# A change to a kernel

A Trainium2 kernel in raw Bass. Each change is traced through the code before it is run; then its result is given, and at the end why.

## The inputs

From the reference program:

~~~python
kernel_name = 'mk_flamingo_gated_d1_seqx_r2_539c44'
~~~

The reference program's inputs, by name, type and shape:

~~~text
x: float32 [16, 256, 2048]
ctx_4096: float32 [16, 256, 2048]
g_xattn: float32 [1]
g_ffn: float32 [1]
L0_xattn_Wq: float32 [256, 256]
L0_xattn_bq: float32 [256]
L0_xattn_Wk: float32 [256, 256]
L0_xattn_bk: float32 [256]
L0_xattn_Wv: float32 [256, 256]
L0_xattn_bv: float32 [256]
L0_xattn_Wo: float32 [256, 256]
L0_xattn_bo: float32 [256]
L0_ffn_router_weight: float32 [64, 2048]
L0_ffn_router_bias: float32 [64]
L0_ffn_expert_bias: float32 [64, 2048]
~~~

## The kernel

This version passes the check below. Parts that the changes do not touch are left out, as marked.

~~~python
from contextlib import ExitStack
import concourse.bass as bass
from concourse import mybir
F32 = mybir.dt.float32
F32R = mybir.dt.float32r
BF16 = mybir.dt.bfloat16
F16 = mybir.dt.float16
I32 = mybir.dt.int32
ALU = mybir.AluOpType
ACT = mybir.ActivationFunctionType
AX = mybir.AxisListType.X
P = 128
SUB = 32
HPG = 4
WINDOW = 16
LEFT = WINDOW // 2
KEYS = 48
CHUNK = 512
NB = CHUNK // SUB
HALF = NB // 2
UNITS = 4
EPS = 1e-5
NEG = -1e30
RSQRT_SEED = 0x5F3759DF
SCORE_SLOTS = 4
TOP = 2.0 ** 15
BLKS = NB + 1
WIN = CHUNK + SUB
def gated_window_attention_and_router(nc, x, ctx, g_xattn, g_ffn, wqT, bq, wkT, bk, wvT, bv, woT, bo,
                                      wrT, rbias, experts, out):
    B, C, T = x.shape
    G = C // P
    NCH = T // CHUNK
    N = B * NCH
    E = wrT.shape[1]
    TB = CHUNK // P
    HD = C // 8
    SCALE = float(HD) ** -0.5
    assert HD == SUB and G == 2 and NCH == 4 and HPG * HD == P and B % 2 == 0
    with ExitStack() as stack:
        def sb(name, shape, dt=F32):
            return stack.enter_context(nc.sbuf_tensor(name, shape, dt))
        def bank(name):
            return stack.enter_context(nc.psum_tensor(name, [P, 512], F32))
        def sem(name):
            return stack.enter_context(nc.semaphore(name))
# ... lines 47 to 52 left out
        c_sq = sb("c_sq", [P, G, CHUNK])
# ... lines 54 to 63 left out
        bias_o = sb("bo_col", [P, G])
# ... lines 65 to 75 left out
        x1 = [sb(f"x1_{i}", [P, G, T]) for i in range(2)]
        x1_t = sb("x1_t", [P, G, TB, P])
        wr = sb("wr", [P, T // P, E])
        ex_hi = sb("ex_hi", [2 * E, T], F32R)
        ex_lo = sb("ex_lo", [E + 2, T], F32R)
        ident = sb("ident", [P, P])
        ident_b = sb("ident_b", [P, P], BF16)
        all_ones = sb("all_ones", [P, P])
# ... lines 84 to 87 left out
        gate_a = sb("gate_a", [P, 1])
        gate_f = sb("gate_f", [P, 1])
        sq = sb("sq", [P, 2, NCH])
# ... lines 91 to 131 left out
        ps_r = bank("ps_r")
        def pair(name):
            return [sem(f"{name}{g}") for g in range(G)]
# ... lines 135 to 140 left out
        r_ld = sem("r_ld")
        sq0_ld = [sem(f"sq0_ld{i}") for i in range(NCH)]
        sq_ld = sem("sq_ld")
# ... lines 144 to 146 left out
        gate_rdy = sem("gate_rdy")
        woh_rdy = sem("woh_rdy")
        wol_rdy = sem("wol_rdy")
        sum_mm = sem("sum_mm")
        sum_rdy = sem("sum_rdy")
        sq_rdy = sem("sq_rdy")
# ... lines 153 to 162 left out
        ex_rdy = sem("ex_rdy")
# ... lines 164 to 217 left out
        def done(per, b, c, off, i):
            return b * (per * NCH) + (per * (c + off) + i + 1)
        def nth(b, c, off):
            return done(1, b, c, off, 0)
        def live(b, c, off):
            return 0 <= NCH * b + c + off < N
        def final(b, g, j):
            return (b + 1) * (NCH * G) + NCH * g + j + 1
        def finishing(b, c):
            return c >= 2 and seq(b - 1)
        def seq(b):
            return 0 <= b < B
        def need(eng, s, value):
            if value > 0:
                eng.wait_ge(s, value)
        def walk(step):
            for n in range(-2, N + NCH):
                step(n // NCH, n % NCH, (n // NCH) % 2)
        def place(c, off):
            return (c + off) % NCH, (c + off) // NCH
        def parity(c, off, par):
            return (par + (c + off) // NCH) % 2
        def cols(ch):
            return slice(ch * CHUNK, (ch + 1) * CHUNK)
        def head(h):
            return slice(SUB * h, SUB * (h + 1))
        def part(words, k):
            v = words.bitcast(F16)
            axes = " ".join(f"a{i}" for i in range(len(v.shape) - 1))
            return v.rearrange(f"{axes} (n k) -> {axes} n k", k=2)[..., k]
        OWN = slice(LEFT, LEFT + CHUNK)
        block = stack.enter_context(nc.Block())
        @block.sync
        def _(sp):
# ... lines 252 to 255 left out
            for ch in range(NCH):
                sp.dma_start(x1[0][:, :, cols(ch)],
                             ctx[0, :, cols(ch)].rearrange("(g p) t -> p g t", g=G)).then_inc(sq0_ld[ch], 16)
            sp.dma_start(wq_raw[:], wqT.rearrange("(g p) o -> p g o", g=G)).then_inc(w_ld, 16)
            sp.dma_start(att[:, :, 0:C], woT.rearrange("(g p) o -> p g o", g=G)).then_inc(w_ld, 16)
            sp.dma_start(bias_q[:], bq).then_inc(w_ld, 16)
            sp.dma_start(bias_o[:], bo).then_inc(w_ld, 16)
            sp.dma_start(gates[:, 0:1], g_xattn.partition_broadcast(P)).then_inc(w_ld, 16)
            sp.dma_start(gates[:, 1:2], g_ffn.partition_broadcast(P)).then_inc(w_ld, 16)
            sp.dma_start(c_in[:], ctx[0, :, cols(0)].rearrange("(g p) t -> p g t", g=G)).then_inc(ctx_in, 16)
            for ch in range(NCH):
                sp.dma_start(x_in[:, :, cols(ch)],
                             x[0, :, cols(ch)].rearrange("(g p) t -> p g t", g=G)).then_inc(x_ld[ch], 16)
            sp.dma_start(c_sq[:], ctx[1, :, cols(0)].rearrange("(g p) t -> p g t", g=G)).then_inc(sq_ld, 16)
            sp.dma_start(rb[:], rbias.partition_broadcast(P)).then_inc(r_ld, 16)
            sp.dma_start(wr[:], wrT.rearrange("(n p) e -> p n e", p=P)).then_inc(r_ld, 16)
            for half in range(2):
                sp.dma_start(x1[1][half * E:(half + 1) * E, 0, :], experts).then_inc(r_ld, 16)
            sp.wait_ge(sq_rdy, NCH + 1)
            sp.dma_start(c_sq[:], ctx[1, :, cols(1)].rearrange("(g p) t -> p g t", g=G)).then_inc(sq_ld, 16)
            def step(b, c, par):
                if live(b, c, 0):
                    turned, freed = nth(b, c, 0), nth(b, c, -1)
                    for g in range(G):
                        need(sp, vt_rdy[g], turned)
                        need(sp, av_mm[g], freed)
                        for h in range(HPG):
                            sp.dma_start(v_diag[head(h), g, :, head(h)],
                                         v_turn[head(h), g].rearrange("p (j d) -> p j d", d=SUB)).then_inc(vd_ld[g], 16)
                if live(b, c, 3) and live(b, c, 2):
                    ch, db = place(c, 3)
                    rows_in = ctx[b + db, :, cols(ch)].rearrange("(g p) t -> p g t", g=G)
                    need(sp, cl_rdy, nth(b, c, 2))
                    sp.dma_start(c_in[:], rows_in).then_inc(ctx_in, 16)
                if live(b, c, 8):
                    ch, db = place(c, 8)
                    rows_in = ctx[b + db, :, cols(ch)].rearrange("(g p) t -> p g t", g=G)
                    need(sp, sq_rdy, nth(b, c, 7))
                    sp.dma_start(c_sq[:], rows_in).then_inc(sq_ld, 16)
                if live(b, c, 0):
                    rows_in = x[b, :, cols(c)].rearrange("(g p) t -> p g t", g=G)
                    for g in range(G):
                        need(sp, x1_rdy[g], nth(b, c, -1))
                    sp.dma_start(x_res[:], rows_in).then_inc(res_in, 16)
                if live(b, c, 5) and live(b, c, 1):
                    ch, db = place(c, 5)
                    rows_in = x[b + db, :, cols(ch)].rearrange("(g p) t -> p g t", g=G)
                    need(sp, xl_rdy, nth(b, c, 1))
                    sp.dma_start(x_in[:, :, cols(ch)], rows_in).then_inc(x_ld[ch], 16)
                if finishing(b, c):
                    g = c - 2
                    rows_out = out[b - 1, g * P:(g + 1) * P, :]
                    need(sp, fin_rdy, final(b - 1, g, NCH - 1))
                    sp.dma_start(rows_out, x1[1 - par][:, g, :]).then_inc(out_st[g], 16)
            walk(step)
            for g in range(G):
                sp.wait_ge(out_st[g], 16 * (B + 1))
            sp.wait_ge(kv_ld, 16 * 4)
            sp.wait_ge(w_ld, 16 * 6)
            sp.wait_ge(r_ld, 16 * 4)
        @block.gpsimd
        def _(pool):
            pool.memset(ident[:], 0.0).then_inc(consts, 1)
            pool.memset(ident_b[:], 0.0).then_inc(consts, 1)
            pool.memset(mask[:], 0.0).then_inc(consts, 1)
            pool.memset(all_ones[:], 1.0).then_inc(consts, 1)
            pool.wait_ge(consts, 4)
            pool.affine_select(out=ident[:], in_=ident[:], compare_op=ALU.not_equal, fill=1.0, base=0,
# ... lines 324 to 327 left out
            for h in range(HPG):
                m = mask[head(h)]
                pool.affine_select(out=m, in_=m, compare_op=ALU.is_ge, fill=NEG, base=0,
                                   pattern=[[0, HALF], [1, KEYS]], channel_multiplier=-1).then_inc(consts, 1)
                pool.wait_ge(consts, 7 + 2 * h)
                pool.affine_select(out=m, in_=m, compare_op=ALU.is_ge, fill=NEG, base=WINDOW - 1,
                                   pattern=[[0, HALF], [-1, KEYS]], channel_multiplier=1).then_inc(consts, 1)
                pool.wait_ge(consts, 8 + 2 * h)
            pool.memset(prob[:], 0.0).then_inc(zeros, 1)
            pool.wait_ge(zeros, 2)
            pool.memset(ex_lo[E:E + 2, :].bitcast(F32), 1.0).then_inc(consts, 1)
            pool.wait_ge(consts, 15)
            def step(b, c, par):
                def halo(off):
                    ch, _ = place(c, off)
                    here = kv_win[(c + off) % 2][:].rearrange("p k g t -> p (k g) t")
                    there = kv_win[(c + off + 1) % 2][:].rearrange("p k g t -> p (k g) t")
                    if live(b, c, off + 1):
                        for g in range(G):
                            need(pool, kh_rdy[g], nth(b, c, off + 1))
                            need(pool, vl_rdy[g], nth(b, c, off + 1))
                        pool.tensor_tensor(pool_pad[:], ident[:, 0:1], ident[:, 0:1], ALU.mult)
                    if live(b, c, off) and ch < 3:
                        pool.tensor_copy(here[:, :, LEFT + CHUNK:], there[:, :, LEFT:SUB]).then_inc(halo_r, 1)
                    if live(b, c, off) and ch == 3:
                        pool.memset(here[:, :, LEFT + CHUNK:], 0.0).then_inc(halo_r, 1)
                    if live(b, c, off + 1) and ch < 3:
                        pool.tensor_copy(there[:, :, 0:LEFT], here[:, :, CHUNK:CHUNK + LEFT]).then_inc(halo_l, 1)
                    if live(b, c, off + 1) and ch == 3:
                        pool.memset(there[:, :, 0:LEFT], 0.0).then_inc(halo_l, 1)
                def attention_low(g):
                    need(pool, ah_rdy[g], nth(b, c, -1))
                    pool.tensor_tensor(att_lo[:, g], att[:, g], att_hi[:, g], ALU.subtract).then_inc(al_rdy[g], 1)
                def context_low():
                    need(pool, ch_rdy, nth(b, c, 2))
                    pool.tensor_tensor(c_lo[:], c_in[:], c_hi[:], ALU.subtract).then_inc(cl_rdy, 1)
                def x_low():
                    ch, _ = place(c, 1)
                    need(pool, xh_rdy, nth(b, c, 1))
                    pool.tensor_tensor(x_lo[:], x_in[:, :, cols(ch)], x_hi[:], ALU.subtract).then_inc(xl_rdy, 1)
                def residual(g):
                    ch, _ = place(c, -1)
                    rows = x1[parity(c, -1, par)][:, g, cols(ch)]
                    need(pool, ob_rdy[g], nth(b, c, -1))
                    need(pool, res_in, nth(b, c, -1) * 16)
                    pool.tensor_tensor(rows, rows, x_res[:, g], ALU.add).then_inc(x1_rdy[g], 1)
                def normalise(u):
                    need(pool, iv_rdy, done(UNITS, b, c, 0, u))
                    pool.tensor_tensor(score[:, u], score[:, u],
                                       p_inv[:, u, :].unsqueeze(2).to_broadcast([P, HALF, KEYS]),
                                       ALU.mult).then_inc(pm_rdy, 1)
                def low(u):
                    need(pool, ph_rdy, done(UNITS, b, c, 0, u))
                    pool.tensor_tensor(part(prob[:, u % 2], 1)[:, :, 0:KEYS], score[:, u],
                                       part(prob[:, u % 2], 0)[:, :, 0:KEYS], ALU.subtract).then_inc(pl_rdy, 1)
                def experts_split():
                    pool.wait_ge(r_ld, 16 * 4)
                    staged = x1[1][:, 0, :]
                    pool.tensor_copy(ex_hi[:], staged).then_inc(ex_rdy, 1)
                    pool.wait_ge(ex_rdy, 1)
                    pool.tensor_tensor(ex_lo[0:E], staged[0:E], ex_hi[0:E], ALU.subtract).then_inc(ex_rdy, 1)
                now, before = live(b, c, 0), live(b, c, -1)
                if live(b, c, 2):
                    context_low()
                if before:
                    attention_low(0)
                    attention_low(1)
                if now:
                    normalise(0)
                if live(b, c, 1):
                    x_low()
                if now:
                    low(0)
                    normalise(1)
                if before:
                    residual(0)
                    residual(1)
                if now:
                    normalise(2)
                    low(1)
                    normalise(3)
                    low(2)
                if live(b, c, 1) or live(b, c, 2):
                    halo(1)
                if now:
                    low(3)
                if b == -1 and c == 3:
                    experts_split()
            walk(step)
        @block.scalar
        def _(act):
            act.wait_ge(kv_ld, 16 * 4)
            act.activation(wkv_hi[:, 0], wkv_raw[:, 0], ACT.Copy).then_inc(wkh_rdy, 1)
            act.activation(x1_t[:, 0], wkv_raw[:, 1].rearrange("p g (k t) -> p (g k) t", t=P), ACT.Square,
                           accum_out=w_sq[:, 0:1]).then_inc(wsq_rdy, 1)
            act.activation(score[:, 0, 0, 0:G], bias_kv[:, 1], ACT.Square, accum_out=w_sq[:, 1:2]).then_inc(wsq_rdy, 1)
            for ch in range(NCH):
                rows = x1[0][:, :, cols(ch)]
                act.wait_ge(sq0_ld[ch], 16)
                act.activation(rows, rows, ACT.Square, accum_out=sq[:, 0, ch:ch + 1]).then_inc(sq_rdy, 1)
            def scale_weights(b, q):
                act.activation(wkv_hi[:, 1], wkv_raw[:, 1], ACT.Copy, scale=v_scale[q][:]).then_inc(wvh_rdy, 1)
            act.wait_ge(sc_step, 4)
            scale_weights(0, 0)
            act.wait_ge(zeros, 2)
            act.wait_ge(sc_rdy, 1)
            def first_queries():
                act.wait_ge(w_ld, 16 * 6)
                act.activation(gate_a[:], gates[:, 0:1], ACT.Tanh).then_inc(gate_rdy, 1)
                act.activation(gate_f[:], gates[:, 1:2], ACT.Tanh).then_inc(gate_rdy, 1)
                act.wait_ge(gate_rdy, 3)
                act.activation(wo_hi[:], att[:, :, 0:C], ACT.Copy).then_inc(woh_rdy, 1)
                act.wait_ge(ln1_rdy, 1)
                for g in range(G):
                    act.activation(wq_hi[:, g], wq_raw[:, g], ACT.Copy, scale=rs_in[:, g:g + 1]).then_inc(wqh_rdy, 1)
                act.wait_ge(sq_ld, 16)
                act.activation(c_sq[:], c_sq[:], ACT.Square, accum_out=sq[:, 1, 0:1]).then_inc(sq_rdy, 1)
            def step(b, c, par):
                def keys_high(g, off):
                    need(act, k_mm[g], nth(b, c, off))
                    need(act, s_mm, done(UNITS, b, c, off - 2, UNITS - 1))
                    need(act, halo_l, nth(b, c, off - 1))
                    act.activation(kv_win[(c + off) % 2][:, 0, g, OWN], ps_j[g][:], ACT.Identity,
                                   bias=bias_kv[:, 0, g:g + 1]).then_inc(kh_rdy[g], 1)
                def values_high(g):
                    need(act, v_mm[g], nth(b, c, 2))
                    need(act, vt_rdy[g], nth(b, c, 0))
                    need(act, halo_l, nth(b, c, 1))
                    act.activation(part(kv_win[c % 2][:, 1, g, OWN], 0), ps_j[g][:], ACT.Identity,
                                   bias=v_bias[parity(c, 2, par)][:, g:g + 1]).then_inc(vh_rdy[g], 1)
                def queries_high(g, off):
                    need(act, q_mm[g], nth(b, c, off))
                    need(act, s_mm, done(UNITS, b, c, off - 1, 2 * g + 1))
                    act.activation(q_col[:, g], ps_s[g][:], ACT.Identity,
                                   bias=bias_q[:, g:g + 1]).then_inc(qh_rdy[g], 1)
                def attention(g):
                    need(act, av_mm[g], nth(b, c, -1))
                    need(act, al_rdy[g], nth(b, c, -2))
                    act.activation(att[:, g], ps_a[g][:], ACT.Copy,
                                   scale=v_unscale[parity(c, -1, par)][:]).then_inc(ae_rdy[g], 1)
                def attention_high(g):
                    need(act, ae_rdy[g], nth(b, c, -1))
                    for i in range(G):
                        need(act, o_mm[i], nth(b, c, -2))
                    act.activation(att_hi[:, g], att[:, g], ACT.Copy).then_inc(ah_rdy[g], 1)
                def copy_rows(g, off):
                    need(act, t_mm[g], nth(b, c, off))
                    need(act, r_mm, nth(b, c, off - 1))
                    act.activation(x1_t[:, g], ps_t[:].rearrange("p (k t) -> p k t", k=TB), ACT.Copy).then_inc(xt_rdy[g], 1)
                def context_high():
                    need(act, ctx_in, nth(b, c, 2) * 16)
                    for g in range(G):
                        need(act, k_mm[g], nth(b, c, 1))
                    need(act, cl_rdy, nth(b, c, 1))
                    act.activation(c_hi[:], c_in[:], ACT.Copy).then_inc(ch_rdy, 1)
                def centre():
                    ch, db = place(c, 1)
                    need(act, x_ld[ch], (b + db + 1) * 16)
                    need(act, ln1_rdy, b + db + 1)
                    for g in range(G):
                        act.activation(x_in[:, g, cols(ch)], x_in[:, g, cols(ch)], ACT.Identity,
                                       bias=neg_mean_in[:, g:g + 1]).then_inc(xc_rdy, 1)
                def x_high():
                    ch, _ = place(c, 1)
                    need(act, xc_rdy, done(2, b, c, 1, 1))
                    for g in range(G):
                        need(act, q_mm[g], nth(b, c, 0))
                    act.activation(x_hi[:], x_in[:, :, cols(ch)], ACT.Copy).then_inc(xh_rdy, 1)
                def exponent(u):
                    need(act, sh_rdy, done(UNITS, b, c, 0, u))
                    act.activation(score[:, u], score[:, u], ACT.Exp, scale=SCALE).then_inc(e_rdy, 1)
                def high(u):
                    need(act, pm_rdy, done(UNITS, b, c, 0, u))
                    need(act, pt_rdy, done(UNITS, b, c, 0, u - 2))
                    act.activation(part(prob[:, u % 2], 0)[:, :, 0:KEYS], score[:, u], ACT.Copy).then_inc(ph_rdy, 1)
                def context_square():
                    need(act, sq_ld, nth(b, c, 7) * 16 - 64)
                    if c == 1:
                        need(act, sq_mm, b + 1)
                    at = (c + 3) % NCH
                    act.activation(c_sq[:], c_sq[:], ACT.Square,
                                   accum_out=sq[:, parity(c, 7, par), at:at + 1]).then_inc(sq_rdy, 1)
                def output_bias(g):
                    ch, _ = place(c, -1)
                    buf = x1[parity(c, -1, par)]
                    need(act, o_mm[g], nth(b, c, -1))
                    if ch == 0:
                        need(act, out_st[g], b * 16)
                    act.activation(buf[:, g, cols(ch)], ps_j[g][:], ACT.Identity,
                                   bias=bias_o[:, g:g + 1]).then_inc(ob_rdy[g], 1)
                now, before = live(b, c, 0), live(b, c, -1)
                if live(b, c, -2):
                    copy_rows(0, -2)
                if live(b, c, 7) and not (b == -1 and c == 2):
                    context_square()
                if live(b, c, 2):
                    context_high()
                if now:
                    queries_high(1, 0)
                if live(b, c, -2):
                    copy_rows(1, -2)
                if before:
                    attention(0)
                if c == 2 and seq(b + 1) and now:
                    need(act, sc_rdy, b + 2)
                    for g in range(G):
                        need(act, v_mm[g], nth(b, c, 1))
                    scale_weights(b + 1, 1 - par)
                if c == 2 and seq(b - 1):
                    need(act, wt_mm, b)
# ... lines 538 to 543 left out
                    attention_high(1)
                if now:
                    exponent(0)
                if c == 3 and seq(b + 1) and now:
                    need(act, ln1_rdy, b + 2)
                    for g in range(G):
                        need(act, q_mm[g], nth(b, c, 0))
                    for g in range(G):
                        act.activation(wq_hi[:, g], wq_raw[:, g], ACT.Copy, scale=rs_in[:, g:g + 1]).then_inc(wqh_rdy, 1)
                if live(b, c, 1):
                    centre()
                    x_high()
                if now:
                    exponent(1)
                    exponent(2)
                if before:
                    output_bias(0)
                if now:
                    high(0)
                if before:
                    output_bias(1)
                if c == 1 and seq(b - 1):
                    need(act, lg_rdy, b * G)
                    for g in range(G):
                        for j in range(2):
                            act.activation(lg[:, g, j], lg[:, g, j], ACT.Exp, bias=neg_top[:, g:g + 1],
                                           accum_out=z_all[:, g, j:j + 1]).then_inc(le_rdy, 1)
                if live(b, c, 2):
                    values_high(0)
                    values_high(1)
                if now:
                    high(1)
                    exponent(3)
                    high(2)
                if live(b, c, 2):
                    keys_high(0, 2)
                if live(b, c, 1):
                    queries_high(0, 1)
                if live(b, c, 2):
                    keys_high(1, 2)
                if now:
                    high(3)
                if b == -1 and c == 2:
                    first_queries()
                    context_square()
            walk(step)
        @block.vector
        def _(dve):
            dve.memset(v_diag[:], 0.0).then_inc(zeros, 1)
            SCALES = 5
            def scales(b, q, stage):
                base = b * SCALES
                if stage == 0:
                    need(dve, sq_mm, b + 1)
                    dve.tensor_reduce(c_sum[:], ps_t[:, 0:NCH], AX, ALU.add).then_inc(sc_step, 1)
                if stage == 1:
                    need(dve, sc_step, base + 1)
                    dve.tensor_scalar(v_root[:], c_sum[:], w_norm[:, 0:1], w_norm[:, 1:2],
                                      ALU.mult, ALU.add).then_inc(sc_step, 1)
                if stage == 2:
                    need(dve, sc_step, base + 2)
                    dve.tensor_scalar(v_root[:].bitcast(I32), v_root[:].bitcast(I32), -0.5, float(RSQRT_SEED),
                                      ALU.mult, ALU.add).then_inc(sc_step, 1)
                if stage == 3:
                    need(dve, sc_step, base + 3)
                    dve.tensor_scalar(v_scale[q][:], v_root[:], TOP, None, ALU.mult).then_inc(sc_step, 1)
                if stage == 4:
                    need(dve, sc_step, base + 4)
                    dve.reciprocal(v_unscale[q][:], v_scale[q][:]).then_inc(sc_step, 1)
                    dve.tensor_scalar(v_bias[q][:], bias_kv[:, 1], v_scale[q][:], None, ALU.mult).then_inc(sc_rdy, 1)
            def weights_low(b, q):
                need(dve, wvh_rdy, b + 1)
                dve.scalar_tensor_tensor(wkv_lo[:, 1], wkv_raw[:, 1], v_scale[q][:], wkv_hi[:, 1],
                                         ALU.mult, ALU.subtract).then_inc(wvl_rdy, 1)
            ROOT = 12
            def inverse_root(chain, base, mv, var, half, nt, rs, neg_mean, ready):
                dve.tensor_scalar(var[:], mv[:, :, 1], EPS, None, ALU.add).then_inc(chain, 1)
                dve.tensor_scalar(half[:], mv[:, :, 1], EPS, -0.5, ALU.add, ALU.mult).then_inc(chain, 1)
                dve.tensor_scalar(neg_mean[:], mv[:, :, 0], -1.0, None, ALU.mult).then_inc(chain, 1)
                dve.wait_ge(chain, base + 3)
                dve.tensor_scalar(rs[:].bitcast(I32), var[:].bitcast(I32), -0.5, float(RSQRT_SEED),
                                  ALU.mult, ALU.add).then_inc(chain, 1)
                for i in range(3):
                    dve.wait_ge(chain, base + 4 + 3 * i)
                    dve.tensor_tensor(nt[:], rs[:], rs[:], ALU.mult).then_inc(chain, 1)
                    dve.wait_ge(chain, base + 5 + 3 * i)
                    dve.tensor_tensor(nt[:], nt[:], half[:], ALU.mult).then_inc(chain, 1)
                    dve.wait_ge(chain, base + 6 + 3 * i)
                    dve.scalar_tensor_tensor(rs[:], nt[:], 1.5, rs[:], ALU.add, ALU.mult
                                             ).then_inc(chain if i < 2 else ready, 1)
            def stats_in(g, ch):
                dve.bn_stats(st_in[:, g, ch], x_in[:, g, cols(ch)]).then_inc(st1_rdy, 1)
            def aggregate_in(b):
                need(dve, st1_rdy, b * (NCH * G) + NCH * G)
                dve.memset(pad[:, 1:2], 0.0).then_inc(aggr1, 1)
                for g in range(G):
                    dve.bn_aggr(mv_in[:, g], st_in[:, g]).then_inc(aggr1, 1)
            def ln1(b):
                need(dve, aggr1, (b + 1) * (G + 1))
                inverse_root(root1, b * ROOT, mv_in, var_in, half_in, nt_in, rs_in, neg_mean_in, ln1_rdy)
            def queries_weight_low(b):
                need(dve, wqh_rdy, (b + 1) * G)
                for g in range(G):
                    dve.scalar_tensor_tensor(wq_lo[:, g], wq_raw[:, g], rs_in[:, g:g + 1], wq_hi[:, g],
                                             ALU.mult, ALU.subtract).then_inc(wql_rdy, 1)
            dve.wait_ge(wkh_rdy, 1)
            dve.tensor_tensor(wkv_lo[:, 0], wkv_raw[:, 0], wkv_hi[:, 0], ALU.subtract).then_inc(wkl_rdy, 1)
            dve.memset(pad[:, 3:4], 0.0).then_inc(fin_rdy, NCH * G)
            for g in range(G):
                dve.memset(pad[:, 4 + g:5 + g], 0.0).then_inc(out_st[g], 16)
            dve.wait_ge(wsq_mm, 1)
            dve.tensor_copy(w_norm[:], ps_t[:, NCH:NCH + 2]).then_inc(wn_rdy, 1)
            dve.wait_ge(wn_rdy, 1)
            for stage in range(SCALES):
                scales(0, 0, stage)
            weights_low(0, 0)
            dve.wait_ge(zeros, 2)
            wo_staged = att[:, :, 0:C]
            def first_statistics():
                dve.wait_ge(gate_rdy, 2)
                dve.tensor_scalar(wo_staged, wo_staged, gate_a[:], None, ALU.mult).then_inc(gate_rdy, 1)
                dve.tensor_scalar(bias_o[:], bias_o[:], gate_a[:], None, ALU.mult).then_inc(sum_rdy, 1)
                for ch in range(NCH):
                    dve.wait_ge(x_ld[ch], 16)
                    for g in range(G):
                        stats_in(g, ch)
                aggregate_in(0)
                ln1(0)
                queries_weight_low(0)
                dve.wait_ge(woh_rdy, 1)
                dve.tensor_tensor(wo_lo[:], wo_staged, wo_hi[:], ALU.subtract).then_inc(wol_rdy, 1)
                dve.wait_ge(sum_rdy, 1)
            ROUTER = 15
            def step(b, c, par):
                def values_low(g):
                    rows = kv_win[c % 2][:, 1, g, OWN]
                    need(dve, vh_rdy[g], nth(b, c, 2))
                    dve.scalar_tensor_tensor(part(rows, 1), ps_j[g][:], v_bias[parity(c, 2, par)][:, g:g + 1],
                                             part(rows, 0), ALU.add, ALU.subtract).then_inc(vl_rdy[g], 1)
                def values_turn(g):
                    need(dve, halo_r, nth(b, c, 0))
                    need(dve, vd_ld[g], nth(b, c, -1) * (16 * HPG))
                    dve.transpose(v_turn[:, g], kv_win[c % 2][:, 1, g]).then_inc(vt_rdy[g], 1)
                def scores_of(u):
                    return ps_s[u % 2][:, 0:HALF * KEYS].rearrange("p (n k) -> p n k", k=KEYS)
                def largest(u):
                    need(dve, s_mm, done(UNITS, b, c, 0, u))
                    dve.tensor_reduce(neg_max[:, u], scores_of(u), AX, ALU.max, negate=True).then_inc(mx_rdy, 1)
                def shift(u):
                    need(dve, mx_rdy, done(UNITS, b, c, 0, u))
                    need(dve, pl_rdy, done(UNITS, b, c, 0, u - SCORE_SLOTS))
                    dve.tensor_tensor(score[:, u], scores_of(u), neg_max[:, u, :].unsqueeze(2).to_broadcast([P, HALF, KEYS]),
                                      ALU.add).then_inc(sh_rdy, 1)
                def total(u):
                    need(dve, e_rdy, done(UNITS, b, c, 0, u))
                    dve.tensor_reduce(p_sum[:, u], score[:, u], AX, ALU.add).then_inc(su_rdy, 1)
                def invert(u):
                    need(dve, su_rdy, done(UNITS, b, c, 0, u))
                    dve.reciprocal(p_inv[:, u], p_sum[:, u]).then_inc(iv_rdy, 1)
                def turn(u, off):
                    need(dve, pl_rdy, done(UNITS, b, c, off, u))
                    need(dve, av_mm[u // 2], nth(b, c, off - 1))
                    dve.transpose(prob_t[:, u // 2, (u % 2) * CHUNK:(u % 2 + 1) * CHUNK],
                                  prob[:, u % 2].rearrange("p n k -> p (n k)")).then_inc(pt_rdy, 1)
                def stats_x1(g):
                    ch, _ = place(c, -1)
                    buf = x1[parity(c, -1, par)]
                    need(dve, x1_rdy[g], nth(b, c, -1))
                    dve.bn_stats(st_x1[:, g, ch], buf[:, g, cols(ch)]).then_inc(st2_rdy, 1)
                def finish(j):
                    g, buf = c - 2, x1[1 - par]
                    need(dve, mix_mm, (b - 1) * (NCH * G) + NCH * g + j + 1)
                    dve.scalar_tensor_tensor(buf[:, g, cols(j)], buf[:, g, cols(j)], row_a[:, g:g + 1],
                                             ps_a[j % 2][:], ALU.mult, ALU.add).then_inc(fin_rdy, 1)
                if b == 0 and c == 0:
                    dve.wait_ge(sum_mm, 1)
                    dve.tensor_copy(wr_sum[:], ps_r[:, 0:E]).then_inc(sum_rdy, 1)
                if b == 0 and c == 1:
                    dve.wait_ge(sum_rdy, 2)
                now, before, stats = live(b, c, 0), live(b, c, -1), live(b, c, 4) and live(b, c, 0)
                scaling = c == 1 and seq(b + 1) and now
# ... lines 725 to 830 left out
            def router_logits(b, stage):
                base = (b - 1) * ROUTER
                if stage == 0:
                    need(dve, r_mm, (b - 1) * NCH + NCH)
                    need(dve, ln2_rdy, b)
                    for g in range(G):
                        dve.scalar_tensor_tensor(wd[:, g, 0:E], wr_sum[:], neg_mean_x1[:, g:g + 1],
                                                 ps_r[:, g * E:(g + 1) * E], ALU.mult, ALU.add).then_inc(small, 1)
                if stage == 1:
                    dve.wait_ge(small, base + 2)
                    for g in range(G):
                        dve.scalar_tensor_tensor(lg[:, g, 0], wd[:, g, 0:E], rs_x1[:, g:g + 1], rb[:],
                                                 ALU.mult, ALU.add).then_inc(small, 1)
                if stage == 2:
                    dve.wait_ge(small, base + 4)
# ... lines 846 to 848 left out
                if stage == 3:
                    dve.wait_ge(small, base + 7)
                    dve.tensor_scalar(neg_top[:], top[:, :, 0], -1.0, None, ALU.mult).then_inc(small, 1)
                    dve.match_replace(lg[:, 0, 1], top[:, 0], lg[:, 0, 0], NEG).then_inc(lg_rdy, 1)
                    dve.match_replace(lg[:, 1, 1], top[:, 1], lg[:, 1, 0], NEG).then_inc(lg_rdy, 1)
            def router_weights(b, stage):
                base = (b - 1) * ROUTER
                if stage == 0:
                    need(dve, le_rdy, b * (2 * G))
                    need(dve, lg_rdy, b * G)
                    dve.reciprocal(z_inv[:], z_all[:, :, 0]).then_inc(small, 1)
                    dve.tensor_tensor(wd[:, :, 0:E], lg[:, :, 0], lg[:, :, 1], ALU.subtract).then_inc(small, 1)
                if stage == 1:
                    dve.wait_ge(small, base + 10)
                    dve.tensor_scalar(z_inv[:], z_inv[:], gate_f[:], None, ALU.mult).then_inc(small, 1)
                if stage == 2:
                    dve.wait_ge(small, base + 11)
                    dve.tensor_tensor(wd[:, :, 0:E], wd[:, :, 0:E], z_inv[:].unsqueeze(2).to_broadcast([P, G, E]),
                                      ALU.mult).then_inc(small, 1)
                if stage == 3:
                    dve.wait_ge(small, base + 12)
                    dve.tensor_reduce(w_sum[:], wd[:, :, 0:E], AX, ALU.add).then_inc(wsum_rdy, 1)
                if stage == 4:
                    need(dve, wsum_rdy, 3 * b - 2)
                    dve.tensor_tensor(w_sum[:], w_sum[:], rs_x1[:], ALU.mult).then_inc(wsum_rdy, 1)
                if stage == 5:
                    need(dve, wsum_rdy, 3 * b - 1)
                    dve.tensor_scalar(row_a[:], w_sum[:], 1.0, None, ALU.add).then_inc(wsum_rdy, 1)
                    dve.tensor_tensor(wd[:, :, E:E + 1].rearrange("p g o -> p (g o)"), w_sum[:], neg_mean_x1[:],
                                      ALU.mult).then_inc(small, 1)
                    dve.tensor_copy(wd_cat[:, :, 0:E], wd[:, :, 0:E]).then_inc(small, 1)
                if stage == 6:
                    dve.wait_ge(small, base + 14)
                    dve.tensor_tensor(wd_cat[:, :, E:2 * E], wd[:, :, 0:E], wd_cat[:, :, 0:E], ALU.subtract).then_inc(wd_rdy, 1)
                    dve.tensor_copy(wd_cat[:, :, 2 * E:3 * E + 1], wd[:]).then_inc(small, 1)
                if stage == 7:
                    dve.wait_ge(small, base + 15)
                    dve.tensor_tensor(wd_cat[:, :, 3 * E + 1:3 * E + 2], wd[:, :, E:E + 1], wd_cat[:, :, 3 * E:3 * E + 1],
                                      ALU.subtract).then_inc(wd_rdy, 1)
            walk(step)
        @block.tensor
        def _(pe):
            pe.wait_ge(consts, 15)
            pe.wait_ge(wsq_rdy, 2)
            pe.matmul(ps_t[:, NCH:NCH + 2], all_ones[:], w_sq[:, 0:2], start=True, stop=True).then_inc(wsq_mm, 1)
            pe.wait_ge(wn_rdy, 1)
            pe.wait_ge(sq_rdy, NCH)
            pe.matmul(ps_t[:, 0:NCH], all_ones[:], sq[:, 0], start=True, stop=True).then_inc(sq_mm, 1)
            pe.wait_ge(wkl_rdy, 1)
            pe.wait_ge(wvl_rdy, 1)
            def project(dst, w_hi, w_lo, g, hi, lo):
                o = slice(g * P, (g + 1) * P)
                terms = [(w_hi, hi), (w_lo, hi), (w_hi, lo)]
                n = 0
                for w, v in terms:
                    for i in range(G):
                        ins = pe.matmul(dst[:], w[:, i, o], v[:, i], start=(n == 0), stop=(n == 2 * G + 1))
                        n += 1
                return ins
            def step(b, c, par):
                def attend(g):
                    need(pe, pt_rdy, done(UNITS, b, c, -1, 2 * g + 1))
                    need(pe, vd_ld[g], nth(b, c, -1) * (16 * HPG))
                    need(pe, ae_rdy[g], nth(b, c, -2))
                    if c == 3 and seq(b - 1):
                        need(pe, fin_rdy, final(b - 1, 0, 2 + g))
                    if c == 0 and seq(b - 2):
                        need(pe, fin_rdy, final(b - 2, 1, 2 + g))
                    for j in range(BLKS):
                        skip = SUB // 2 if j else 0
                        lo = max(0, (2 * j - 1) * SUB) + skip
                        hi = min(2 * NB * SUB, (2 * j + 1) * SUB)
                        q0 = max(0, (j - 1) * SUB) + skip
                        q1 = min(CHUNK, (j + 1) * SUB)
                        for n, (kv, kp) in enumerate(((0, 0), (1, 0), (0, 1))):
                            ins = pe.matmul(ps_a[g][:, q0:q1], part(v_diag[:, g, j], kv),
                                            part(prob_t[:, g, lo:hi], kp),
                                            start=(j == 0 and n == 0), stop=(j == NB), skip_group_check=True)
                    ins.then_inc(av_mm[g], 1)
                def rows(g, off):
                    ch, _ = place(c, off)
# ... lines 930 to 936 left out
                    for k in range(TB):
                        t = ch * CHUNK + k * P
                        ins = pe.transpose(ps_t[:, k * P:(k + 1) * P], buf[:, g, t:t + P], ident[:])
                    ins.then_inc(t_mm[g], 1)
                def scores(u):
                    g, half = u // 2, u % 2
# ... lines 943 to 951 left out
                    for n in range(HALF):
                        at = (half * HALF + n) * SUB
                        for h in range(HPG):
                            ins = pe.matmul(s[head(h), n * KEYS:(n + 1) * KEYS], q_col[head(h), g, at:at + SUB],
                                            kv_win[c % 2][head(h), 0, g, at:at + KEYS],
                                            start=False, stop=(n == HALF - 1), skip_group_check=True)
                    ins.then_inc(s_mm, 1)
                def mixture(j):
                    g = c - 2
                    need(pe, wt_rdy, 2 * b)
                    if b == 1:
                        need(pe, ex_rdy, 2)
                    if j < 2 and live(b, c, -1):
                        need(pe, ae_rdy[j], nth(b, c, -1))
# ... lines 966 to 968 left out
                    else:
                        need(pe, fin_rdy, final(b - 1, g, j - 2))
                    pe.matmul(ps_a[j % 2][:], wd_both[:, g], ex_hi[:, cols(j)], start=True, stop=False)
                    pe.matmul(ps_a[j % 2][:], wd_one[:, g], ex_lo[:, cols(j)], start=False, stop=True).then_inc(mix_mm, 1)
                def output(g):
                    for i in range(G):
                        need(pe, al_rdy[i], nth(b, c, -1))
                    if b == 0 and c == 1:
                        need(pe, wol_rdy, 1)
                    if live(b, c, 1):
                        need(pe, kh_rdy[g], nth(b, c, 1))
                    project(ps_j[g], wo_hi, wo_lo, g, att_hi, att_lo).then_inc(o_mm[g], 1)
                def router():
                    ch, _ = place(c, -2)
                    need(pe, xt_rdy[1], nth(b, c, -2))
                    if ch == 0:
                        need(pe, lg_rdy, b * G)
                        if b == 0:
                            need(pe, sum_rdy, 2)
                    for k in range(TB):
                        for g in range(G):
                            ins = pe.matmul(ps_r[:, g * E:(g + 1) * E], x1_t[:, g, k], wr[:, ch * TB + k],
                                            start=(ch == 0 and k == 0 and g == 0),
                                            stop=(ch == NCH - 1 and k == TB - 1), skip_group_check=True)
                    ins.then_inc(r_mm, 1)
                def values(g):
                    need(pe, cl_rdy, nth(b, c, 2))
                    if live(b, c, -1):
                        need(pe, ob_rdy[g], nth(b, c, -1))
                    else:
                        need(pe, kh_rdy[g], nth(b, c, 1))
                    if c == 2:
                        need(pe, wvl_rdy, b + 2)
                    project(ps_j[g], wkv_hi[:, 1], wkv_lo[:, 1], g, c_hi, c_lo).then_inc(v_mm[g], 1)
                def keys(g):
                    need(pe, vl_rdy[g], nth(b, c, 2))
                    project(ps_j[g], wkv_hi[:, 0], wkv_lo[:, 0], g, c_hi, c_lo).then_inc(k_mm[g], 1)
                def queries(g, off):
                    ch, db = place(c, off)
                    need(pe, xl_rdy, nth(b, c, off))
                    if ch == 0:
                        need(pe, wql_rdy, (b + db + 1) * G)
                    need(pe, sh_rdy, done(UNITS, b, c, off - 1, 2 + g))
                    project(ps_s[g], wq_hi, wq_lo, g, x_hi, x_lo).then_inc(q_mm[g], 1)
                now, before = live(b, c, 0), live(b, c, -1)
                if before:
                    attend(0)
                if now:
                    queries(1, 0)
                if live(b, c, -2):
                    rows(1, -2)
                if now:
                    scores(0)
                if before:
                    attend(1)
                if c == 2 and seq(b - 1):
                    need(pe, wd_rdy, 2 * b)
                    need(pe, xt_rdy[1], nth(b, c, -2) if live(b, c, -2) else N)
                    for g in range(G):
                        pe.transpose(ps_t[:, g * P:(g + 1) * P], wd_cat[:, g, 0:2 * E].bitcast(F32), ident[:])
                    for g in range(G):
                        ins = pe.transpose(ps_t[0:E + 2, (G + g) * P:(G + g + 1) * P],
                                           wd_cat[:, g, 2 * E:3 * E + 2].bitcast(F32), ident[:])
                    ins.then_inc(wt_mm, 1)
                if c == 1 and seq(b + 1) and now:
                    need(pe, sq_rdy, nth(b, c, 6))
                    need(pe, xt_rdy[1], nth(b, c, -2))
                    pe.matmul(ps_t[:, 0:NCH], all_ones[:], sq[:, 1 - par], start=True, stop=True).then_inc(sq_mm, 1)
                if live(b, c, -2):
                    router()
# ... lines 1039 to 1051 left out
                if live(b, c, 2):
                    values(0)
                    values(1)
                if finishing(b, c):
                    mixture(3)
                if live(b, c, 1):
                    queries(0, 1)
                if before:
                    rows(0, -1)
                if live(b, c, 2):
                    keys(0)
                    keys(1)
                if b == -1 and c == 3:
                    pe.wait_ge(r_ld, 16 * 4)
                    for k in range(T // P):
                        ins = pe.matmul(ps_r[:, 0:E], all_ones[:], wr[:, k], start=(k == 0), stop=(k == T // P - 1))
                    ins.then_inc(sum_mm, 1)
            walk(step)
def kernel(**inputs):
    import numpy as np
    import concourse.bacc as bacc
    from concourse import mybir as _mybir
    from concourse.bass_utils import run_bass_kernel_spmd as run
    a = {k: np.asarray(v) for k, v in inputs.items()}
    col = lambda v: np.ascontiguousarray(v.reshape(2, 128).T)
    arrays = {
        "x_dram": a["x"], "ctx_dram": a["ctx_4096"], "g_xattn_dram": a["g_xattn"], "g_ffn_dram": a["g_ffn"],
        "wqT_dram": a["L0_xattn_Wq"].T, "bq_dram": col(a["L0_xattn_bq"]),
        "wkT_dram": a["L0_xattn_Wk"].T, "bk_dram": col(a["L0_xattn_bk"]),
        "wvT_dram": a["L0_xattn_Wv"].T, "bv_dram": col(a["L0_xattn_bv"]),
        "woT_dram": a["L0_xattn_Wo"].T, "bo_dram": col(a["L0_xattn_bo"]),
        "wrT_dram": a["L0_ffn_router_weight"].T, "rbias_dram": a["L0_ffn_router_bias"],
        "experts_dram": a["L0_ffn_expert_bias"],
    }
    arrays = {k: np.ascontiguousarray(v) for k, v in arrays.items()}
    nc = bacc.Bacc("TRN2", target_bir_lowering=False, num_devices=1)
    args = [nc.dram_tensor(k, v.shape, _mybir.dt.from_np(v.dtype), kind="ExternalInput").ap() for k, v in arrays.items()]
    args.append(nc.dram_tensor("out_dram", a["x"].shape, _mybir.dt.float32, kind="ExternalOutput").ap())
    gated_window_attention_and_router(nc, *args)
    r = run(nc, [arrays], core_ids=[0])
    return r.results[0]["out_dram"]
~~~

## The check

Each version is built for the chip and then run in the instruction-level simulator with its race detector on. The run must end, and the outputs must be finite and agree with the reference within bounds. A version can fail by a data race, a semaphore race, a deadlock, NaN or inf, wrong values, a read of memory that it has not written, or a refusal by the build. The simulator fills memory that was never written with NaN and refuses most reads of bytes that still belong to an earlier tile. The race detector takes semaphore waits and drains, with what follows from them, as order. Queue order serves between TensorE's matmuls and transposes, except in the row-tile case below; on another engine it does not order a compute instruction's write after an earlier compute instruction's read, whatever the distance. It also counts as data races, when nothing orders them, two engines on one PSUM bank and 32-partition quadrant, reads included; two matmuls from different row tiles of one tiling mode into one bank and quadrant; and two Pool instructions in which different Q7 cores both read or both write the same 16 partitions, the cores being counted from each operand's start partition. A wait on an engine's compute instruction covers its earlier compute instructions. Most reads of SBUF or PSUM bytes last written under another tensor's name are refused, padding included.

## Change 1, to the kernel above

~~~diff
--- before.py
+++ after.py
@@ -337,6 +337,13 @@
             pool.wait_ge(zeros, 2)
             pool.memset(ex_lo[E:E + 2, :].bitcast(F32), 1.0).then_inc(consts, 1)
             pool.wait_ge(consts, 15)
+            staged = x1[1][:, 0, :]
+            def experts_high():
+                pool.wait_ge(r_ld, 16 * 4)
+                pool.tensor_copy(ex_hi[:], staged).then_inc(ex_rdy, 1)
+            def experts_low():
+                pool.wait_ge(ex_rdy, 1)
+                pool.tensor_tensor(ex_lo[0:E], staged[0:E], ex_hi[0:E], ALU.subtract).then_inc(ex_rdy, 1)
             def step(b, c, par):
                 def halo(off):
                     ch, _ = place(c, off)
@@ -380,15 +387,11 @@
                     need(pool, ph_rdy, done(UNITS, b, c, 0, u))
                     pool.tensor_tensor(part(prob[:, u % 2], 1)[:, :, 0:KEYS], score[:, u],
                                        part(prob[:, u % 2], 0)[:, :, 0:KEYS], ALU.subtract).then_inc(pl_rdy, 1)
-                def experts_split():
-                    pool.wait_ge(r_ld, 16 * 4)
-                    staged = x1[1][:, 0, :]
-                    pool.tensor_copy(ex_hi[:], staged).then_inc(ex_rdy, 1)
-                    pool.wait_ge(ex_rdy, 1)
-                    pool.tensor_tensor(ex_lo[0:E], staged[0:E], ex_hi[0:E], ALU.subtract).then_inc(ex_rdy, 1)
                 now, before = live(b, c, 0), live(b, c, -1)
                 if live(b, c, 2):
                     context_low()
+                if b == -1 and c == 3:
+                    experts_high()
                 if before:
                     attention_low(0)
                     attention_low(1)
@@ -396,6 +399,8 @@
                     normalise(0)
                 if live(b, c, 1):
                     x_low()
+                if b == -1 and c == 3:
+                    experts_low()
                 if now:
                     low(0)
                     normalise(1)
@@ -411,8 +416,6 @@
                     halo(1)
                 if now:
                     low(3)
-                if b == -1 and c == 3:
-                    experts_split()
             walk(step)
         @block.scalar
         def _(act):
@@ -431,17 +434,19 @@
             scale_weights(0, 0)
             act.wait_ge(zeros, 2)
             act.wait_ge(sc_rdy, 1)
-            def first_queries():
+            def first_gates():
                 act.wait_ge(w_ld, 16 * 6)
                 act.activation(gate_a[:], gates[:, 0:1], ACT.Tanh).then_inc(gate_rdy, 1)
                 act.activation(gate_f[:], gates[:, 1:2], ACT.Tanh).then_inc(gate_rdy, 1)
                 act.wait_ge(gate_rdy, 3)
                 act.activation(wo_hi[:], att[:, :, 0:C], ACT.Copy).then_inc(woh_rdy, 1)
+            def next_square(ch):
+                act.wait_ge(sq_ld, 16 * (ch + 1))
+                act.activation(c_sq[:], c_sq[:], ACT.Square, accum_out=sq[:, 1, ch:ch + 1]).then_inc(sq_rdy, 1)
+            def first_queries():
                 act.wait_ge(ln1_rdy, 1)
                 for g in range(G):
                     act.activation(wq_hi[:, g], wq_raw[:, g], ACT.Copy, scale=rs_in[:, g:g + 1]).then_inc(wqh_rdy, 1)
-                act.wait_ge(sq_ld, 16)
-                act.activation(c_sq[:], c_sq[:], ACT.Square, accum_out=sq[:, 1, 0:1]).then_inc(sq_rdy, 1)
             def step(b, c, par):
                 def keys_high(g, off):
                     need(act, k_mm[g], nth(b, c, off))
@@ -518,10 +523,15 @@
                 now, before = live(b, c, 0), live(b, c, -1)
                 if live(b, c, -2):
                     copy_rows(0, -2)
-                if live(b, c, 7) and not (b == -1 and c == 2):
+                if live(b, c, 7) and now:
                     context_square()
                 if live(b, c, 2):
                     context_high()
+                if b == -1 and c == 2:
+                    first_gates()
+                if b == -1 and c == 3:
+                    next_square(0)
+                    first_queries()
                 if now:
                     queries_high(1, 0)
                 if live(b, c, -2):
@@ -553,6 +563,8 @@
                 if live(b, c, 1):
                     centre()
                     x_high()
+                if b == -1 and c == 3:
+                    next_square(1)
                 if now:
                     exponent(1)
                     exponent(2)
@@ -583,9 +595,8 @@
                     keys_high(1, 2)
                 if now:
                     high(3)
-                if b == -1 and c == 2:
-                    first_queries()
-                    context_square()
+                if b == -1 and c == 3:
+                    next_square(2)
             walk(step)
         @block.vector
         def _(dve):
@@ -659,10 +670,10 @@
             weights_low(0, 0)
             dve.wait_ge(zeros, 2)
             wo_staged = att[:, :, 0:C]
+            dve.wait_ge(gate_rdy, 2)
+            dve.tensor_scalar(wo_staged, wo_staged, gate_a[:], None, ALU.mult).then_inc(gate_rdy, 1)
+            dve.tensor_scalar(bias_o[:], bias_o[:], gate_a[:], None, ALU.mult).then_inc(sum_rdy, 1)
             def first_statistics():
-                dve.wait_ge(gate_rdy, 2)
-                dve.tensor_scalar(wo_staged, wo_staged, gate_a[:], None, ALU.mult).then_inc(gate_rdy, 1)
-                dve.tensor_scalar(bias_o[:], bias_o[:], gate_a[:], None, ALU.mult).then_inc(sum_rdy, 1)
                 for ch in range(NCH):
                     dve.wait_ge(x_ld[ch], 16)
                     for g in range(G):
@@ -1011,6 +1022,11 @@
                     need(pe, sh_rdy, done(UNITS, b, c, off - 1, 2 + g))
                     project(ps_s[g], wq_hi, wq_lo, g, x_hi, x_lo).then_inc(q_mm[g], 1)
                 now, before = live(b, c, 0), live(b, c, -1)
+                if b == -1 and c == 3:
+                    pe.wait_ge(r_ld, 16 * 4)
+                    for k in range(T // P):
+                        ins = pe.matmul(ps_r[:, 0:E], all_ones[:], wr[:, k], start=(k == 0), stop=(k == T // P - 1))
+                    ins.then_inc(sum_mm, 1)
                 if before:
                     attend(0)
                 if now:
@@ -1061,11 +1077,6 @@
                 if live(b, c, 2):
                     keys(0)
                     keys(1)
-                if b == -1 and c == 3:
-                    pe.wait_ge(r_ld, 16 * 4)
-                    for k in range(T // P):
-                        ins = pe.matmul(ps_r[:, 0:E], all_ones[:], wr[:, k], start=(k == 0), stop=(k == T // P - 1))
-                    ins.then_inc(sum_mm, 1)
             walk(step)
 def kernel(**inputs):
     import numpy as np
~~~

### Trace

1. Hunks in order.
   - Pool preamble: `experts_high` (r_ld, ex_hi, ex_rdy) and `experts_low` (ex_lo, ex_rdy) replace `experts_split`, and `staged` is hoisted.
   - Pool step: the old definition goes. `experts_high` runs at b=-1, c=3 after `context_low`, `experts_low` after `x_low`, and the call at the end of the step goes.
   - Scalar: `first_queries` splits into `first_gates` (w_ld, gate_rdy, att, wo_hi, woh_rdy), `next_square(ch)` (sq_ld, c_sq, sq, sq_rdy) and a shorter `first_queries` (ln1_rdy, wq_hi).
   - Scalar step: `context_square` is now guarded by `now`. `first_gates` runs at c=2; `next_square(0)` and `first_queries` at c=3 after `context_high`; `next_square(1)` after `x_high`; `next_square(2)` at the end. The old calls at the end of c=2 go.
   - Vector: the gate scaling of `wo_staged` and `bias_o` moves ahead of the walk.
   - Tensor: the all-ones sum over `wr` into `ps_r` moves from the end to the start of step b=-1, c=3.

2. Pool hunks. Step n=-1 is b=-1, c=3. `experts_high` waits `r_ld` >= 64, which covers both halves loaded into `x1[1][..., 0, :]` and the two other loads. `experts_low` waits `ex_rdy` >= 1, so the cross-instruction read of `ex_hi` has a semaphore. The write of `ex_lo[0:E]` avoids the ones in rows E to E+1. `x1[1]` is next written for an odd batch, at n=5 at the earliest through `output_bias`, whose chain of waits passes later Pool work. The split itself closes, provided Pool reaches it.

3. Vector hunk. Does the earlier `dve.wait_ge(gate_rdy, 2)` block something that Scalar needs first? Before `first_gates`, Scalar needs `sc_step` >= 4, `zeros` >= 2, `sc_rdy` >= 1 and, in step n=-2, `context_high`. The first and third come from `scales(0, 0, stage)`, earlier in Vector's program. `zeros` comes from the `v_diag` and `prob` memsets. At n=-2 `context_high` needs `ctx_in` >= nth(-1,2,2)*16 = (-4+4+1)*16 = 16, and its `k_mm` and `cl_rdy` values are 0. So Scalar emits both tanh increments, Vector answers with the third, and `act.wait_ge(gate_rdy, 3)` passes. The `att` and `bias_o` reads follow `w_ld` >= 96 through the tanh results. This closes.

4. Tensor hunk. At n=-1 the sum waits `r_ld` >= 64, whose loads Sync issues before its first wait on `sq_rdy`. No earlier matmul of the printed walk uses `ps_r`: `router` needs live(b,c,-2), first true at n=2. Vector's copy waits `sum_mm` >= 1 at n=0. Queue order serves between the Tensor instructions, so the move closes.

5. The `c_sq` chain: who makes `sq_rdy` reach the values that Sync waits for? Before the walk Sync runs:
   `sp.wait_ge(sq_rdy, NCH + 1)`
   and then loads chunk 1 of batch 1 into `c_sq`. NCH is 4, so the wait is for 5. Scalar's preamble loop gives 4. In the earlier version the fifth came at the end of step n=-2, inside `first_queries`, and a sixth from the `context_square()` after it.

6. Scalar in the new version, step n=-2 (b=-1, c=2).
   - `copy_rows` is off.
   - `if live(b, c, 7) and now:` has now = live(-1,2,0), that is 0 <= -2, false, so no square.
   - `context_high` runs on the first `ctx_in` load (16), then `first_gates`.
   - `values_high` and `keys_high` follow. `first_queries` and every `next_square` require c == 3.
   So `sq_rdy` is still 4 when Scalar leaves this step.

7. Scalar, step n=-1 (b=-1, c=3). `now` is live(-1,3,0), false, so `context_square` is skipped again. The next call is `context_high`, before the new block:
   `need(act, ctx_in, nth(b, c, 2) * 16)`
   nth(-1,3,2) = -4 + (3+2) + 1 = 2, so the wait is for 32. Only after it stands
   `next_square(0)`
   whose `.then_inc(sq_rdy, 1)` would make 5.

8. Who raises `ctx_in` to 32? Before the walk Sync issues one load `sp.dma_start(c_in[:], ctx[0, :, cols(0)]...)`, worth 16. The second is in Sync's `step` at n=-2, under `if live(b, c, 3) and live(b, c, 2)`, after `need(sp, cl_rdy, nth(b, c, 2))`. That step follows `sp.wait_ge(sq_rdy, NCH + 1)` in Sync's program, and the diff has no hunk in the sync block. A sequencer stopped at a wait does not go on to issue the later DMA.

9. The cycle is therefore: Sync waits `sq_rdy` >= 5 before it can load `c_in` a second time; Scalar waits `ctx_in` >= 32 in `context_high` before `next_square(0)` can make `sq_rdy` 5.

10. Can an unseen line break it? Sync's lines 252 to 255 stand before the loads; the printed final wait `kv_ld` >= 16*4 calls for four loads there. Other unseen `sq_rdy` increments are ruled out by the counts: `need(sp, sq_rdy, nth(b, c, 7))` at n=-2 is nth(-1,2,7) = 6, which is 4 + 1 + 1 in the earlier version, one per square. An extra `ctx_in` increment would likewise upset `nth(...) * 16`, one load per chunk. The cycle stands.

11. Other engines around the stop. Pool waits in `context_low` at n=-1 for `ch_rdy` >= 2, so `experts_high` is never reached. Vector's `queries_weight_low(0)` waits for `wqh_rdy` >= 2, which `first_queries` behind the stop would give. Its call lies in left-out lines, but it cannot release Sync or Scalar.

12. Remaining place: would the squares themselves be ordered? `next_square(ch)` waits `sq_ld` >= 16*(ch+1), and each reload waits on the preceding square, so the accesses are ordered if reached. The printed lines up to the stop show no race: the moved gate scaling and sum are both semaphore-ordered (steps 3 and 4).

13. Weighing: one certain fault, met on every schedule at step n=-1, with Sync and Scalar each holding what the other waits for. The forecast is a deadlock, before any output is stored.

Verdict before the run: it deadlocks (chance of passing: 3 in 100).

### Result

The version deadlocked.

~~~text
DeadlockException: Deadlock detected!
simulate(): machine quiescent with 12 timeline(s) still parked — deadlock:
  Core 0: ACT waits for SP, SP waits for ACT.
  Core 0: ACT is stuck at I-3922 (EventSemaphore, just before kernel.py:487): ctx_in (Sem100) is 16 and must be >= 32. SP I-79 (DMACopy, kernel.py:289) would add 16, but comes 1 instruction after I-77, where SP is stuck; 62 more instructions would add to it.
  Core 0: SP is stuck at I-77 (DMACopy, kernel.py:275): sq_rdy (Sem125) is 4 and must be >= 5. ACT I-3926 (Activation, kernel.py:445) would add 1, but comes 3 instructions after I-3922, where ACT is stuck; 59 more instructions would add to it.
  Core 0: DVE is stuck at I-9440 (TensorScalarPtr, kernel.py:658): wqh_rdy (Sem137) is 0 and must be >= 2. ACT I-3928 (Activation, kernel.py:449) would add 1, but comes 4 instructions after I-3922, where ACT is stuck; 31 more instructions wou
~~~

## Trying a fix

Steps 5 to 9 found it: SP I-77 is the wait for sq_rdy >= 5, ACT I-3922 the wait for ctx_in >= 32, and DVE's wqh_rdy stop follows, as step 11 says. The first square needs only sq_ld >= 16, so it belongs before the second context_high.

~~~diff
--- before.py
+++ after.py
@@ -530,6 +530,6 @@
                 if b == -1 and c == 2:
                     first_gates()
+                    next_square(0)
                 if b == -1 and c == 3:
-                    next_square(0)
                     first_queries()
                 if now:
~~~

The first square now runs in step n=-2; its load is issued before SP's wait, so sq_rdy reaches 5, SP loads c_in again and ctx_in reaches 32. SP's next waits, for 6 and 7, are met by next_square(1) and next_square(2), ahead of which Scalar needs no load queued behind them. The count entering n=0 stays 7. The remaining risk is a race in the moved experts or gates, or in left-out Vector lines; it looks small. Chance of passing: 90 in 100.

The patched version passed the check.

The pass confirms that the fifth `sq_rdy` increment, given in step n=-2, breaks the cycle; on a chip the patched version was not run. It cures the fault: no wait is dropped, loosened or added; one square moves earlier in Scalar's queue. `next_square(2)` itself takes the load behind the wait for 6, which `next_square(1)` meets first. It gives up the first square's move to c == 3, while the other moves stay. By the code, a call directly before `context_high()` at c == 3 would also break the cycle and keep that move, since `next_square(0)` waits for `sq_ld` alone; that was not run.

## Why change 1 failed

The deciding rule is borne out by the message, which places each missing increment after its engine's stop: an engine that stops at a wait does not issue its later instructions. Before the change the first square came near the end of Scalar's previous step, followed there only by the second square, and so ahead of the second `context_high`.

A chip would hang too: the Trainium skill on debugging hangs names unsatisfiable semaphore waits as a usual cause. That is not run.

The trace in hindsight. Steps 7 to 9 decided it, and they hold. Step 11 slips in a detail: the call of `queries_weight_low(0)` is printed, in `first_statistics`; it is the call of `first_statistics` that lies in left-out lines. Step 10 guessed at Sync's lines 252 to 255 from the printed `kv_ld` total; the counts in the message bear out that no unseen line adds an increment before the stop. Step 11's Pool stop at `ch_rdy` >= 2 is not in the part of the message shown. The failing run did not reach the expert split of step 2, the squares of step 12 or the copy at n=0 that step 4 names. By the code it did reach step 4's sum: Scalar's `keys_high` at c=2 needs the keys that end the Tensor engine's step there, and Sync issues the `r_ld` loads before its stop. The patched version keeps the moved split, sum and gate scaling, so its pass supports them for the simulator.

To carry over. When a change moves an increment later on one engine, find every wait whose count needs that increment, and check that nothing which the moved instruction's engine must first receive, directly or through other engines, depends on an instruction queued behind such a wait.
